# A change to a kernel

A Trainium2 kernel in raw Bass. Each change is traced through the code before it is run; then its result is given, and at the end why.

## The inputs

From the reference program:

~~~python
kernel_name = 'mk_vit_tower_postln_d2_tok_img768_r4_66b065'
~~~

The reference program's inputs, by name, type and shape:

~~~text
x: float32 [32, 3, 84, 84]
L0_tok_conv_w: float32 [192, 3, 16, 16]
L0_tok_conv_b: float32 [192]
L0_tok_pos_table: float32 [1024, 192]
L0_attn_Wq: float32 [192, 48]
L0_attn_Wkv: float32 [192, 384]
L0_attn_Wproj: float32 [192, 192]
L0_attn_bproj: float32 [192]
L0_ffn_Wg: float32 [192, 8]
L0_ffn_W1: float32 [8, 192, 768]
L0_ffn_b1: float32 [8, 768]
L0_ffn_W2: float32 [8, 768, 192]
L0_ffn_b2: float32 [8, 192]
L1_attn_Wq: float32 [192, 384]
L1_attn_Wk: float32 [192, 384]
L1_attn_Wv: float32 [192, 192]
L1_attn_lambda_p: float32 [12, 1, 1]
L1_attn_Wo: float32 [192, 192]
L1_attn_bo: float32 [192]
L1_ffn_Wg: float32 [8, 192]
L1_ffn_bg: float32 [8]
L1_ffn_Wqkv: float32 [576, 192]
L1_ffn_bqkv: float32 [576]
L1_ffn_Wproj: float32 [192, 192]
L1_ffn_bproj: float32 [192]
L1_ffn_A: float32 [8, 16, 192]
L1_ffn_ba: float32 [8, 16]
L1_ffn_Bm: float32 [8, 576, 16]
L1_ffn_bb: float32 [8, 576]
~~~

## The kernel

This version passes the check below. Parts that the changes do not touch are left out, as marked.

~~~python
from contextlib import ExitStack
import concourse.bass as bass
from concourse import mybir
F32 = mybir.dt.float32
F32R = mybir.dt.float32r
BF16 = mybir.dt.bfloat16
I32 = mybir.dt.int32
ALU = mybir.AluOpType
ACT = mybir.ActivationFunctionType
AX = mybir.AxisListType
B, CIN, IMG, PATCH = 32, 3, 84, 16
SIDE = 32
NB = IMG // PATCH
N = NB * NB
T = B * N
C = 192
CA, CB = 128, C - 128
KP = CIN * PATCH * PATCH
KCH = KP // 128
TT = (T + 127) // 128
TP = TT * 128
PAIRS = (TT + 1) // 2
IG = 4
G = B // IG
# ... lines 25 to 27 left out
E, HID = 8, 768
HC = HID // 128
TOPK = 2
PICKS = TOPK * TT
# ... lines 32 to 40 stand in the diff
KV = 2 * C
WC = 256
H1, D1 = 12, 16
# ... lines 44 to 47 left out
MOEC = [("tri", 128), ("every", 128), ("iota128", 128), ("ids", 3 * PICKS), ("thr", THR), ("before", (E + 1) * E), ("over", E),
        ("iota_blk", NBLK), ("spare_row", NBLK)]
EXACT = 3 * 128 + 3 * PICKS
# ... lines 51 to 55 left out
def rows(t):
    return min(128, T - 128 * t)
def view(ap, dims):
    return bass.AP(tensor=ap.tensor, offset=ap.offset, ap=[list(ap.ap[0])] + [list(d) for d in dims])
def build(nc, io):
    with ExitStack() as ctx:
        def sb(name, shape, dt=F32, scope=ctx):
            return scope.enter_context(nc.sbuf_tensor(name, shape, dt))
        def sem(name):
            return ctx.enter_context(nc.semaphore(name))
        ps = ctx.enter_context(nc.psum_tensor("ps", [128, 8, 512], F32))
        consts = sb("consts", [128, sum(w for _, w in CONSTS)])
        w0a, w0b = (sb(n, [r, sum(w for _, w in cols)]) for n, r, cols in (("w0a", 128, W0A), ("w0b", CB + 1, W0B)))
        w1a, w1b = (sb(n, [r, sum(w for _, w in cols)]) for n, r, cols in (("w1a", 128, W1A), ("w1b", 104, W1B)))
        def col(pack, cols, name, r0=0, r1=None):
            at = 0
            for n, width in cols:
                if n == name:
                    return pack[r0:r1 if r1 else pack.shape[0], at:at + width]
# ... lines 75 to 79 left out
        moec = sb("moec", [128, sum(w for _, w in MOEC)])
        moec_h = sb("moec_h", [128, EXACT], BF16)
        tri, every, iota128, ids = (col(moec_h, MOEC[:4], n) for n in ("tri", "every", "iota128", "ids"))
        thresholds, before, over_base = (col(moec, MOEC, n) for n in ("thr", "before", "over"))
        iota_blk, spare_row = (col(moec, MOEC, n) for n in ("iota_blk", "spare_row"))
# ... lines 85 to 88 left out
        b2r = col(w0b, W0B, "b2", 0, E)
# ... lines 90 to 93 left out
        at_a, at_b = (sum(w for _, w in cols[:k]) for cols, k in ((W1A, 5), (W1B, 4)))
# ... lines 95 to 101 left out
        x_tok = sb("x_tok", [128, TT, C])
# ... lines 103 to 107 left out
        xa = sb("xa", [CA, TP])
        xb = sb("xb", [CB + 1, TP])
        xpa = sb("xpa", [CA, 32 * B])
        xpb = sb("xpb", [104, 32 * B])
        gate_w = sb("gate_w", [128, 8, G, E])
# ... lines 113 to 118 stand in the diff
        k0 = sb("k0", [128, G, H0, 32], scope=early)
        v0 = sb("v0", [128, 4, H0, IG, D0], scope=early)
        q0 = sb("q0", [128, 2, 2, B // 2, N], scope=early)
# ... lines 122 to 126 left out
        pat_lo = sb("pat_lo", [128, 2, CA + T], F32R, scope=early)
        early.close()
        late = ExitStack()
        v_bd = sb("v_bd", [128, B, 3, 64], scope=late)
        p1 = sb("p1", [128, 2, 3, HQ, 32], scope=late)
# ... lines 132 to 141 stand in the diff
        sb("beside_wqk", [128, 2336], scope=late)
        qT = sb("qT", [128, 3, 2, HALF + 8], scope=late)
# ... lines 144 to 151 stand in the diff
            pos = sb("pos", [128, 2, N], scope=first)
            wkv_hi = sb("wkv_hi", [128, 2, KV], F32R, scope=first)
            wkv_lo = sb("wkv_lo", [128, 2, KV], F32R, scope=first)
            warm = sb("warm", [128, 128], scope=first)
# ... lines 156 to 161 stand in the diff
        over_at = sb("over_at", [128, E + 1], scope=ffn)
# ... lines 163 to 169 stand in the diff
        in_row = sb("in_row", [128, PICKS, 128], BF16, scope=ffn)
        in_blk = sb("in_blk", [128, PICKS, NBLK], BF16, scope=ffn)
        blk_ids = sb("blk_ids", [128, PICKS, NBLK, 3], BF16, scope=ffn)
        found = sb("found", [128, NBLK, 3], scope=ffn)
        from_at = sb("from_at", [128, NBLK], scope=ffn)
        blk_cmp = sb("blk_cmp", [128, NDYN, E], scope=ffn)
        blk_sum = sb("blk_sum", [128, NDYN], scope=ffn)
        blk_expert = sb("blk_expert", [128, NDYN], I32, scope=ffn)
        unused = sb("unused", [128, NBLK], scope=ffn)
        from_row = sb("from_row", [128, NBLK], I32, scope=ffn)
# ... lines 180 to 186 stand in the diff
        ffn.close()
        k_bd = sb("k_bd", [128, 3, HQ, T])
        x_hi = sb("x_hi", [CA, T], F32R)
        x_lo = sb("x_lo", [CA, T], F32R)
        xt_hi = sb("xt_hi", [128, T], F32R)
        xt_lo = sb("xt_lo", [128, T], F32R)
        v_f = sb("v_f", [128, G, C])
        hw_tok = sb("hw_tok", [128, G, 128])
        p1T = sb("p1T", [128, 2, 3, 128])
        oa = sb("oa", [CA, T])
# ... lines 197 to 201 left out
        w_in = [sem(f"w_in{b}") for b in range(WBUF)]
        rows_out = sem("rows_out")
        gathered = [sem(f"gathered{b}") for b in range(XBUF)]
        scattered = [sem(f"scattered{b}") for b in range(YBUF)]
        y2_in = [sem(f"y2_in{p}") for p in range(PAIRS)]
        out_sent = sem("out_sent")
        pool_set = sem("pool_set")
        vbd_zero = sem("vbd_zero")
# ... lines 210 to 212 left out
        chunk_done, conv_done = sem("chunk_done"), sem("conv_done")
# ... lines 214 to 219 left out
        kv_ready = sem("kv_ready")
# ... lines 221 to 228 left out
        proj_ready = sem("proj_ready")
# ... lines 230 to 233 left out
        x_cast, x_split, x_twice = sem("x_cast"), sem("x_split"), sem("x_twice")
        logits_ready, logits_read = sem("logits_ready"), sem("logits_read")
        shift_ready, gexp_ready, gates_ready = sem("shift_ready"), sem("gexp_ready"), sem("gates_ready")
        gT_ready, gT_done = sem("gT_ready"), sem("gT_done")
        gT_dve = sem("gT_dve")
        picks_ready, ranks_ready = sem("picks_ready"), sem("ranks_ready")
        onehot_ready, ids_ready = sem("onehot_ready"), sem("ids_ready")
        from_ready, to_ready, expert_ready = sem("from_ready"), sem("to_ready"), sem("expert_ready")
# ... lines 242 to 248 stand in the diff
        ch_act, ch_dve = sem("ch_act"), sem("ch_dve")
        v_ready, v_flat, v_placed = sem("v_ready"), sem("v_flat"), sem("v_placed")
        e_scaled = sem("e_scaled")
# ... lines 252 to 256 left out
        def wait(eng, s, value):
            if not isinstance(value, int) or value > 0:
                eng.wait_ge(s, value)
        X_BANK = [6, 7, 0, 1]
        TURN = {2: 0, 3: 1}
        def tok_bank(first, t):
            return ps[0:rows(t), first + t // 2, (t % 2) * C:(t % 2) * C + C]
        def spread(dst, src, j):
            whole = 512 // N
            cut = 512 - whole * N
            if j == 0:
                return [(view(dst[:, 0:1], [[32, whole], [1, N]]), view(src[:, 0:1], [[N, whole], [1, N]])),
                        (dst[:, 32 * whole:32 * whole + cut], src[:, whole * N:512])]
            rest = N - cut
            return [(dst[:, 32 * whole + cut:32 * whole + N], src[:, 0:rest]),
                    (view(dst[:, 32 * (whole + 1):32 * (whole + 1) + 1], [[32, B - whole - 1], [1, N]]),
                     view(src[:, rest:rest + 1], [[N, B - whole - 1], [1, N]]))]
        def dense(x):
            return x.rearrange("p (b n) -> p b n", n=N)
        def unpadded(x):
            return view(x[:, 0:1], [[32, B], [1, N]])
# ... lines 278 to 284 left out
        def images(x, n):
            return view(x[:, 32 * HALF_IMG * n:32 * HALF_IMG * n + 1], [[32, HALF_IMG], [1, N]])
        def tokens(x, n):
            return x[:, HALF * n:HALF * n + HALF].rearrange("p (b t) -> p b t", t=N)
        def adapter_out(g):
            return ps[:, HA_BANK[g], (128 + E) * (g % 3):(128 + E) * (g % 3) + 128 + E]
# ... lines 291 to 300 stand in the diff
            return (q0[rr, par, a, 8 * n:8 * n + 8, :],
                    view(ps[rr, 6 + n, N * par:N * par + 1], [[2 * N, 8], [1, N]]))
        def slotted(x, n):
            return view(x[:, 16 * B * n:16 * B * n + 1], [[32, B // 2], [1, N]])
        def dense_half(x, n):
            return view(x[:, HALF * n:HALF * n + 1], [[N, B // 2], [1, N]])
        def round_of(r):
            return ps[:, r, 0:16 * D0].rearrange("p (k e) -> p k e", e=D0)
        def keys0(g, r0, r1):
            return k0[r0:r1, g, :, 0:D0], ps[r0:r1, 4 + g % 2, 0:C].rearrange("p (h e) -> p h e", e=D0)
# ... lines 311 to 313 left out
        def reorder(h, half):
            pairs = []
            for rr in range(4):
# ... lines 317 to 321 left out
                pairs.append((view(dst, [[16 * N, 2], [2 * N, B // 4], [1, count]]),
                              view(src, [[512, 2], [2 * N, B // 4], [4, count]])))
# ... lines 324 to 331 left out
        def _(sp):
            def load(dst, src, s):
                sp.dma_start(dst, src).then_inc(s, 16)
                return 16
            for k in range(KCH):
                load(pat[:, k, :], io["pat"][128 * k:128 * k + 128, :], patch_in[k])
                if k == 1:
                    load(pos_t[:, :, :], io["pos_t"].rearrange("p (s n) -> p s n", s=2), pos_in)
            load(w0a[:, :], io["w0a"], w0_in)
            load(w0b[:, :], io["w0b"], w0_in)
# ... lines 342 to 362 stand in the diff
                e = sp.value_load(blk_expert[0:1, j - E:j - E + 1], min_val=0, max_val=E - 1)
                load_block(j, e)
            for b in range(YBUF):
                sp.wait_ge(scattered[b], 16 * len(range(b, NBLK, YBUF)))
            for p in range(PAIRS):
                t0, t1 = 2 * p, min(2 * p + 2, TT)
                n = rows(t0)
                for k in range(TOPK):
                    r0 = T * k + 128 * t0
                    load(y2[0:n, t0:t1, k, :], io["y_rows"][r0:r0 + n * (t1 - t0), :].rearrange("(t p) c -> p t c", p=n), y2_in[p])
            for t in range(TT):
                sp.wait_ge(x_ready, 3 * TT + t + 1)
                load(io["out"][128 * t:128 * t + rows(t), :], x_tok[0:rows(t), t, :], out_sent)
            sp.wait_ge(out_sent, 16 * TT)
        @block.gpsimd
        def _(pool):
            count = {}
            def fill(ap, value, s):
                pool.memset(ap, value).then_inc(s, 1)
                count[s] = count.get(s, 0) + 1
                pool.wait_ge(s, count[s])
            fill(xpb[:, :], 0.0, pool_set)
            fill(xpb[CB:CB + 1, :], 1.0, pool_set)
            fill(x0_hi[:, :].bitcast(F32), 0.0, pool_set)
            fill(x0_lo[:, :].bitcast(F32), 0.0, pool_set)
            fill(x0_tail[:, :].bitcast(F32), 0.0, pool_set)
            fill(k0[:, :, :, D0:32], 0.0, pool_set)
            fill(v0[:, :, :, :, :], 0.0, pool_set)
            fill(q0[:, :, :, :, :], 0.0, pool_set)
            fill(a0[:, :, :, :, :, D0:32], 0.0, pool_set)
            fill(o0[:, :], 1.0, pool_set)
            fill(xa[:, T:TP], 0.0, pool_set)
            fill(xb[0:CB, T:TP], 0.0, pool_set)
            fill(mv[:, :, :], 1.0, pool_set)
            fill(neg_half[:, :], -0.5, pool_set)
            fill(xb[CB:CB + 1, :], 1.0, pool_set)
# ... lines 399 to 412 left out
            for r in range(3):
                pool.wait_ge(inv_ready, r + 1)
                wait(pool, a0T_ready, r - 1)
# ... lines 416 to 420 left out
            def rsqrt(layer):
                for pair in range(PAIRS):
                    ts = slice(2 * pair, min(2 * pair + 2, TT))
                    pool.wait_ge(veps_ready, PAIRS * layer + pair + 1)
# ... lines 425 to 431 stand in the diff
            fill(ob[CB:CB + 1, :], 1.0, vbd_zero)
            fill(hwT[:, :], 0.0, vbd_zero)
            fill(lam[:, :, :, :], 1.0, vbd_zero)
            fill(xpa[:, :], 0.0, vbd_zero)
            fill(xpb[0:CB, :], 0.0, vbd_zero)
# ... lines 437 to 442 left out
            def gather(j):
                b = j % XBUF
                if j >= XBUF:
                    pool.wait_ge(xs_turned, j - XBUF + 1)
                pool.indirect_dma_start(xs[:, b, :], None, io["x_rows"], bass.IndirectOffsetOnAxis(from_row[:, j:j + 1], 0)).then_inc(gathered[b], 16)
            def scatter(j):
                b = j % YBUF
                pool.wait_ge(ys_done, j + 1)
                pool.indirect_dma_start(io["y_rows"], bass.IndirectOffsetOnAxis(to_row[:, j:j + 1], 0), ys[:, b, :], None).then_inc(scattered[b], 16)
            pool.wait_ge(rows_out, 16 * PAIRS)
            pool.wait_ge(from_ready, 1)
            for j in range(XBUF):
                gather(j)
            pool.wait_ge(to_ready, 1)
            for j in range(NBLK):
                if j + XBUF < NBLK:
                    gather(j + XBUF)
# ... lines 460 to 466 stand in the diff
            def low_parts(n):
                pool.wait_ge(x_cast, 3 * n + 1)
# ... lines 469 to 475 left out
            def place_values(call, n, first, last):
                pool.wait_ge(v_flat, 4 * call + 2 * n + 2)
                if call:
                    pool.wait_ge(o1_ready, G)
                pool.wait_ge(x_split, 2 * n + 2)
                for k in range(first, last):
                    i, h = k // HQ, k % HQ
                    src = view(v_f[32 * i:32 * i + 32, 4 * n, 16 * h:16 * h + 1], [[C, 4], [64, 3], [1, 16]])
                    dst = view(v_bd[32 * h:32 * h + 32, 4 * n * IG + i, 0, 16 * h:16 * h + 1], [[IG * C, 4], [64, 3], [1, 16]])
                    pool.tensor_copy(dst, src).then_inc(v_placed, 1)
                    pool.wait_ge(v_placed, 32 * call + 16 * n + k + 1)
            def add_sets(g):
# ... lines 488 to 491 left out
                pool.tensor_tensor(p1[:, g % 2, 0:2, :, 0:N], blk[:, :, 0], blk[:, :, 1], ALU.add)
                pool.tensor_tensor(p1[:, g % 2, 2, :, 0:N], blk[:, 0, 2], blk[:, 1, 2], ALU.add).then_inc(p1_ready, 1)
# ... lines 494 to 517 left out
        def _(pe):
            def keep_busy(bank, n, width=128):
                for _ in range(n):
                    pe.matmul(ps[:, bank, 0:width], ident, w1a[:, 0:width] if width > 128 else ident, start=True, stop=True)
            def to_channels(layer, first, tiles):
                for t in tiles:
# ... lines 524 to 535 left out
                    pe.transpose(ps[0:CB, first + 2 + t // 4, at:at + n], x_tok[0:n, t, CA:C], ident[0:n, 0:n]).then_inc(xT_ready, 1)
# ... lines 537 to 541 left out
            for k in range(KCH):
# ... lines 543 to 553 left out
                for n in range(2):
# ... lines 555 to 558 left out
                    if final:
                        mm.then_inc(conv_done, 1)
# ... lines 561 to 567 left out
            def keys_values(g):
# ... lines 569 to 584 left out
                pe.matmul(out, padded(x0_tail, g), wkv_lo[:, 1, :], start=False, stop=True).then_inc(kv_ready, 1)
# ... lines 586 to 594 left out
            def turn_a0(r):
# ... lines 596 to 599 left out
                pe.wait_ge(kv_act, G)
                pe.wait_ge(kv_dve, G)
                wait(pe, a0T_done, r - 1)
# ... lines 603 to 623 left out
            def project0(t):
# ... lines 625 to 628 left out
                mm.then_inc(proj_ready, 1)
# ... lines 630 to 660 left out
            def turn_pair(p):
                if p == 0:
                    keep_busy(1, 2)
                for t in range(2 * p, min(2 * p + 2, TT)):
                    n, at = rows(t), 128 * (t % 2)
                    pe.wait_ge(x_ready, t + 1)
                    pe.transpose(ps[:, X_BANK[p], at:at + n], x_tok[0:n, t, 0:CA], ident[0:n, 0:n])
                    mm = pe.transpose(ps[:, X_BANK[p], 256 + at:256 + at + n], x_tok[0:n, t, CB:C], ident[0:n, 0:n])
                mm.then_inc(x_turned, 1)
                if p < PAIRS - 1:
                    keep_busy(1, 2)
            def logits(p):
                pe.wait_ge(xab_done, p + 1)
                for t in range(2 * p, min(2 * p + 2, TT)):
                    cols = slice(128 * t, 128 * t + 128)
# ... lines 676 to 678 left out
            for p in range(PAIRS):
# ... lines 680 to 682 left out
            logits(PAIRS - 1).then_inc(logits_ready, 1)
            pe.wait_ge(wlate_in, 32)
            keep_busy(3, 3, 384)
            pe.wait_ge(moec_cast, 1)
            pe.wait_ge(picks_ready, 1)
            for t in range(TT - 1):
                pe.matmul(ps[:, 5, E * (t + 1):E * (TT + 1)].rearrange("p (t e) -> p t e", e=E), every, view(pick_mask[:, t, :], [[0, TT - t], [1, E]]),
                          start=(t == 0), stop=False, skip_group_check=True)
            pe.matmul(ps[:, 5, 0:E * (TT - 1)], tri, pick_mask[:, 0:TT - 1, :], start=False, stop=False, skip_group_check=True)
            n = rows(TT - 1)
            pe.matmul(ps[:, 5, E * (TT - 1):E * TT], tri[0:n, :], pick_mask[0:n, TT - 1, :], start=False, stop=False, skip_group_check=True)
            pe.matmul(ps[:, 5, E * TT:E * (TT + 1)], every[0:n, :], pick_mask[0:n, TT - 1, :], start=False, stop=True, skip_group_check=True).then_inc(ranks_ready, 1)
            pe.wait_ge(gates_ready, 1)
            for t in range(TT):
# ... lines 697 to 703 stand in the diff
                n = rows(i % TT)
                mm = pe.matmul(ps[:, 6, 0:3 * NBLK], in_row[0:n, i, :], blk_ids[0:n, i, :, :].rearrange("p b v -> p (b v)"), start=(i == 0), stop=(i == PICKS - 1))
            mm.then_inc(ids_ready, 1)
# ... lines 707 to 744 stand in the diff
            block_in(0)
            for j in range(NBLK):
                if j + 2 < NBLK:
                    turn_rows(j + 2)
# ... lines 749 to 756 stand in the diff
                    out = ps[:, V_BANKS[call][n][(g % 4) // 2], 256 * (g % 2):256 * (g % 2) + C]
                    x, w = terms[k]
                    mm = pe.matmul(out, padded(x, g), w, start=(k == 0 and g % 2 == 0), stop=(k == len(terms) - 1), skip_group_check=True)
                return mm
            def scores(call, g, slots):
                if g >= 2:
                    pe.wait_ge(s1_shifted, G * call + g - 1)
                for bank, slot, row, stack in slots:
                    for i in range(IG):
# ... lines 766 to 768 left out
                        mm = pe.matmul(ps[32 * i:32 * i + 32, 2 * (g % 2) + bank, 4 * N * slot:4 * N * slot + 4 * N],
                                       qT[row:row + 64, stack, g // 4, at:at + 32], keys, start=True, stop=True)
                mm.then_inc(s1_ready, 1)
            def turn(call, g):
                n = G * call + g
# ... lines 774 to 779 left out
            def times_v(call, g):
                n = G * call + g
# ... lines 782 to 793 left out
            def project(call, t, wa, wb):
                pe.wait_ge(o1_done, G * call + last_group(t) + 1)
                if t >= 4 and t % 2 == 0:
                    pe.wait_ge(summed, PAIRS * (1 + call) + t // 2 - 1)
                cols = slice(128 * t, 128 * t + rows(t))
                out = ps[0:rows(t), PROJ_BANKS[t // 2], (t % 2) * C:(t % 2) * C + C]
                pe.matmul(out, oa[:, cols], wa, start=True, stop=False)
                pe.matmul(out, ob[:, cols], wb, start=False, stop=True).then_inc(proj_ready, 1)
            def late_steps(call, slots, wa, wb):
                for step in range(4, G + 3):
                    if step < G + 2:
                        keep_busy(2 * (step % 2), 1, 384)
                    if step < G:
# ... lines 807 to 809 left out
                    if step <= G + 1:
# ... lines 811 to 815 left out
                for t in range(TT):
                    if last_group(t) + 4 > G + 2:
                        project(call, t, wa, wb)
            to_channels(2, 4, range(4))
            pe.wait_ge(wlate_in, 32)
            pe.wait_ge(ch_act, 2)
# ... lines 822 to 828 stand in the diff
                at = (2 * C if kind == "k" else 0) + 128 * stack
                cols, tok = slice(at, at + 128), slice(n * HALF, n * HALF + HALF)
                out = ps[:, QK_BANKS[n][job], 0:HALF]
# ... lines 832 to 884 left out
            adapters(range(4, G)).then_inc(logits_ready, 1)
# ... lines 886 to 944 left out
        def _(act):
# ... lines 946 to 966 left out
            def tail_out(n):
                act.wait_ge(conv_done, n + 1)
# ... lines 969 to 975 left out
            def kv_out(g):
                act.wait_ge(kv_ready, g + 1)
# ... lines 978 to 987 left out
            def exp0(r):
                act.wait_ge(s0_shifted, r + 1)
                wait(act, a0_ready, r - 1)
# ... lines 991 to 1026 left out
            copy(moec_h[:, :], moec[:, 0:EXACT]).then_inc(moec_cast, 1)
            for p in range(PAIRS):
# ... lines 1029 to 1038 left out
            copy(wqk_tail[0:CB, :], wqk1b).then_inc(wqk_cast, 1)
            act.wait_ge(gT_ready, 1)
            copy(gatesT[:, 0:512], ps[0:E, 0, 0:512])
# ... lines 1042 to 1051 stand in the diff
                if first == 4:
                    act.wait_ge(xT_ready, 4)
                else:
# ... lines 1055 to 1080 left out
            def exp_out(call, g):
                act.wait_ge(s1_shifted, G * call + g + 1)
# ... lines 1083 to 1086 left out
            def p1T_out(call, g):
                act.wait_ge(p1T_ready, G * call + g + 1)
                if g >= 2 or call:
                    act.wait_ge(o1_ready, G * call + g - 1)
                copy(p1T[:, g % 2, :, :], ps[:, 4, 0:384]).then_inc(p1T_done, 1)
            def o_out(call, g):
                act.wait_ge(o1_ready, G * call + g + 1)
# ... lines 1094 to 1170 left out
        def _(dve):
# ... lines 1172 to 1179 left out
            for k in range(KCH):
# ... lines 1181 to 1184 left out
                dve.tensor_tensor(lo[:, 0:CA], pat[:, k, 0:CA], hi[:, 0:CA].bitcast(F32), ALU.subtract).then_inc(pat_low, 1)
                dve.tensor_tensor(hi[:, C:WC], pat[:, k, CA:C], hi[:, CA:C].bitcast(F32), ALU.subtract).then_inc(pat_low, 1)
# ... lines 1187 to 1190 left out
                if k == 3:
                    dve.wait_ge(pos_in, 16)
                    for s, m in ((0, CA), (1, CB)):
                        dve.tensor_scalar(pos[0:m, s, :], pos_t[0:m, s, 0:N], pos_t[0:m, s, N:N + 1], None, ALU.add).then_inc(pos_ready, 1)
# ... lines 1195 to 1198 left out
            def x0_out(n):
# ... lines 1200 to 1202 left out
                dve.wait_ge(conv_done, n + 1)
                dve.tensor_tensor(dense0(xpa[:, tok]), dense0(ps[:, n, 0:HALF]), again(CA, 0), ALU.add).then_inc(x0_done, 1)
# ... lines 1205 to 1207 left out
                dve.tensor_tensor(dense0(xpb[0:CB, tok]), dense0(xpb[0:CB, tok]), again(CB, 1), ALU.add).then_inc(tail_summed, 1)
                dve.wait_ge(tail_summed, n + 1)
                dve.tensor_tensor(xpb[0:CB, tok], xpb[0:CB, tok], ps[0:CB, 2 + n, 0:HALF], ALU.add).then_inc(x0_done, 1)
# ... lines 1211 to 1240 left out
            def kv_out(g):
                dve.wait_ge(kv_ready, g + 1)
# ... lines 1243 to 1277 left out
            def stats_of(layer, pair, first, res):
                t0, t1 = 2 * pair, min(2 * pair + 2, TT)
# ... lines 1280 to 1289 left out
                elif layer == 0:
                    dve.wait_ge(proj_ready, t1)
                else:
                    dve.wait_ge(proj_ready, (layer - (layer > 1)) * TT + t1)
                    dve.tensor_tensor(h_tok[0:n, t0:t1, :], ps[0:n, first, 0:(t1 - t0) * C].rearrange("p (t c) -> p t c", c=C),
                                      res[0:n, t0:t1, :], ALU.add).then_inc(summed, 1)
                if layer:
                    dve.wait_ge(summed, PAIRS * (layer - 1) + pair + 1)
# ... lines 1298 to 1303 left out
                dve.tensor_scalar(veps[:, t0:t1], mv[:, t0:t1, 1], EPS, None, ALU.add).then_inc(veps_ready, 1)
            def normalized(layer, pair):
                dve.wait_ge(rstd_ready, PAIRS * layer + pair + 1)
# ... lines 1307 to 1318 left out
            def gating(n, factor, src):
# ... lines 1320 to 1342 left out
                if n == 0:
                    dve.tensor_tensor(pick_mask[:, :, :], W(3), W(4), ALU.add).then_inc(picks_ready, 1)
# ... lines 1345 to 1355 left out
            link(dve.tensor_tensor(over_cmp[:, :].rearrange("p (e m) -> p e m", m=THR), over(totals, THR), view(thresholds, [[0, E], [1, THR]]), ALU.is_gt))
            link(dve.tensor_reduce(over_count[:, :], over_cmp[:, :].rearrange("p (e m) -> p e m", m=THR), AX.X, ALU.add))
            link(dve.tensor_tensor(over_part[:, :, :], view(over_count[:, :], [[0, E + 1], [1, E]]), before.rearrange("p (i n) -> p i n", i=E + 1), ALU.mult))
            link(dve.tensor_reduce(over_at[:, :], over_part[:, :, :], AX.X, ALU.add))
            link(dve.scalar_tensor_tensor(over_to[:, :], over_at[:, 0:E], 128.0, over_base, ALU.mult, ALU.add))
            link(dve.scalar_tensor_tensor(places[:, 0], rank, 128.0, view(over_to[:, :], [[0, TT], [1, E]]), ALU.is_ge, ALU.mult))
            link(dve.tensor_tensor(places[:, 1], rank, places[:, 0], ALU.add))
            link(dve.tensor_tensor(picked[:, :, :, :], hot, view(places[:, 1, 0, 0:1], [[0, TOPK], [1, TT * E]]).rearrange("p k (t e) -> p k t e", e=E), ALU.mult))
            link(dve.tensor_reduce(pick_at[:, 0, :].rearrange("p (k t) -> p k t", k=TOPK), picked[:, :, :, :], AX.X, ALU.add))
            first_e = gate_s[:, 2:4, 0:TT]
            link(dve.scalar_tensor_tensor(slots[:, 0, :].rearrange("p (k t) -> p k t", k=TOPK), first_e, 128.0,
                                          pick_at[:, 0, :].rearrange("p (k t) -> p k t", k=TOPK), ALU.mult, ALU.add))
            link(dve.tensor_scalar(slots[:, 1, :], slots[:, 0, :], 7, None, ALU.arith_shift_right))
            link(dve.scalar_tensor_tensor(slot_row[:, :], slots[:, 1, :], -128.0, slots[:, 0, :], ALU.mult, ALU.add))
            link(dve.tensor_tensor(in_blk[:, :, :], over(slots[:, 1, :], NBLK), view(iota_blk, [[0, PICKS], [1, NBLK]]), ALU.is_equal))
            dve.tensor_tensor(blk_ids[:, :, :, :], over(in_blk[:, :, :], 3), view(ids, [[3, PICKS], [0, NBLK], [1, 3]]), ALU.mult)
            for k in range(TOPK):
                part = slice(TT * k, TT * k + TT)
                dve.tensor_tensor(in_row[:, part, :], over(slot_row[:, part], 128), view(iota128, [[0, TT], [1, 128]]), ALU.is_equal).then_inc(onehot_ready, 1)
            link(dve.tensor_tensor(picked[:, :, :, :], hot, view(gates[:, 0, 0:1], [[0, TOPK], [1, TT * E]]).rearrange("p k (t e) -> p k t e", e=E), ALU.mult))
            dve.tensor_reduce(pick_at[:, 1, :].rearrange("p (k t) -> p k t", k=TOPK), picked[:, :, :, :], AX.X, ALU.add)
            dve.wait_ge(ids_ready, 1)
            link(dve.tensor_copy(found[:, :, :], ps[:, 6, 0:3 * NBLK].rearrange("p (b v) -> p b v", v=3)))
            link(dve.scalar_tensor_tensor(from_at[:, :], found[:, :, 0], -1.0, found[:, :, 1], ALU.add, ALU.add))
            dve.tensor_scalar(from_row[:, :], from_at[:, :], 0.0, None, ALU.max).then_inc(from_ready, 1)
            link(dve.scalar_tensor_tensor(unused[:, :], found[:, :, 0], 0.0, spare_row, ALU.is_equal, ALU.mult))
            link(dve.tensor_tensor(unused[:, :], unused[:, :], found[:, :, 0], ALU.add))
            dve.scalar_tensor_tensor(to_row[:, :], unused[:, :], -1.0, found[:, :, 2], ALU.add, ALU.add).then_inc(to_ready, 1)
# ... lines 1384 to 1413 stand in the diff
                dve.tensor_tensor(k_bd[:, stack, :, n * HALF:n * HALF + HALF], view(src, [[0, HQ], [1, HALF]]),
                                  over(head_mask1[:, :], HALF), ALU.mult).then_inc(qk_dve, 1)
            dve.wait_ge(qk_ready, 1)
# ... lines 1417 to 1421 left out
            for out, in_ in spread(xpb[0:CB], ps[0:CB, 7, :], 1):
                ins = dve.tensor_copy(out, in_)
            ins.then_inc(ch_dve, 1)
# ... lines 1425 to 1431 stand in the diff
                def shift(g):
                    n = G * call + g
                    dve.wait_ge(s1_ready, n + 1)
                    first = 2 * (g % 2)
                    if two_sets:
                        parts = [(0, 24, view(ps[:, first, 0:1], [[512, 2], [N, 12], [1, N]]))]
                    else:
                        parts = [(0, 8, view(ps[:, first, 0:1], [[N, 8], [1, N]])), (8, 12, view(ps[:, first + 1, 0:1], [[N, 4], [1, N]]))]
# ... lines 1440 to 1450 left out
                def norm(g):
                    n = G * call + g
# ... lines 1453 to 1456 left out
                    link(dve.tensor_reduce(total, e, AX.X, ALU.add))
# ... lines 1458 to 1462 left out
                    else:
                        dve.wait_ge(p1T_ready, n - 1)
                        dve.tensor_tensor(view(p[:, 0, 0, 0:1], [[256, 2], [32, HQ], [1, N]]),
# ... lines 1466 to 1497 left out
def kernel(**inputs):
# ... lines 1499 to 1513 left out
    def pack(rows, cols, parts):
        out = np.zeros((rows, sum(w for _, w in cols)), np.float32)
        c = 0
        for name, width in cols:
            for r, v in parts[name]:
                out[r:r + v.shape[0], c:c + width] = v
            c += width
        return out
    wq0 = np.zeros((C, 2, 2, 32), np.float32)
    wq0[:, :, :, :D0] = a["L0_attn_Wq"].reshape(C, 1, 2, D0)
    wp0 = np.zeros((4, 32, 2, C), np.float32)
    wp0[:, :D0] = a["L0_attn_Wproj"].reshape(2, 4, D0, C).transpose(1, 2, 0, 3)
    wp0[0, D0, 0] = a["L0_attn_bproj"]
    full = {
        "wkv0": a["L0_attn_Wkv"], "wq0": wq0.reshape(C, 128), "wg0": a["L0_ffn_Wg"],
        "wq1": stacked(a["L1_attn_Wq"]), "wk1": stacked(a["L1_attn_Wk"]), "wv1": a["L1_attn_Wv"],
        "wo1": a["L1_attn_Wo"], "wg2": a["L1_ffn_Wg"].T, "wa2": a["L1_ffn_A"].reshape(E * R, C).T,
        "wqkv": cut(a["L1_ffn_Wqkv"].T), "wp2": a["L1_ffn_Wproj"].T,
    }
    bias = {"wo1": a["L1_attn_bo"], "wg2": a["L1_ffn_bg"], "wa2": a["L1_ffn_ba"].reshape(-1),
            "wqkv": cut(a["L1_ffn_bqkv"]), "wp2": a["L1_ffn_bproj"]}
    top = {k: [(0, v[:CA])] for k, v in full.items()}
    low = {k: [(0, v[CA:])] + ([(CB, bias[k][None])] if k in bias else []) for k, v in full.items()}
    top["wp0"] = [(0, wp0.reshape(128, 2 * C))]
    top["lam"] = [(0, np.broadcast_to(a["L1_attn_lambda_p"].reshape(1, H1), (128, H1)))]
    top["wbm"] = [(0, cut(a["L1_ffn_Bm"].transpose(0, 2, 1).reshape(E * R, 3 * C)))]
    low["b2"] = [(0, a["L0_ffn_b2"])]
    low["wqkv"].append((96, cut(a["L1_ffn_bb"])))
    consts = {
        "ident": [(0, np.eye(128))],
        "mask1": [(0, row[:, None] % 64 // D1 == np.arange(HQ)[None, :])],
        "iota8": [(0, np.tile(np.arange(E) - E, (128, 1)))],
    }
    everywhere = lambda v: [(0, np.broadcast_to(np.asarray(v, np.float32).reshape(1, -1), (128, np.size(v))))]
    e_of, blk = np.arange(E), np.arange(NBLK)
    first_id = np.concatenate([T * k + 128 * np.arange(TT) for k in range(TOPK)])
    moec = {
        "tri": [(0, row[:, None] < row[None, :])], "every": [(0, np.ones((128, 128)))],
        "iota128": everywhere(row), "thr": everywhere(128 * np.arange(1, THR + 1)),
        "before": everywhere(e_of[None, :] < np.arange(E + 1)[:, None]),
        "over": everywhere(128 * (E - 1 - e_of)), "iota_blk": everywhere(blk - E),
        "ids": [(0, np.stack([np.broadcast_to(row[:, None] + 1, (128, PICKS)), np.broadcast_to(first_id % T, (128, PICKS)),
                              np.broadcast_to(first_id, (128, PICKS))], axis=-1).reshape(128, -1))],
# ... lines 1557 to 1564 stand in the diff
        pos_t[s, :m, :N], pos_t[s, :m, N] = pos.T[part], a["L0_tok_conv_b"][part]
    arrays = {
        "pat": np.concatenate([a["L0_tok_conv_w"].reshape(C, KP).T, x.transpose(1, 3, 5, 0, 2, 4).reshape(KP, T)], axis=1),
        "pos_t": pos_t.transpose(1, 0, 2).reshape(128, 2 * (N + 1)),
# ... lines 1569 to 1575 stand in the diff
    for name, v in arrays.items():
        feed[f"in_{name}"] = np.ascontiguousarray(v)
        io[name] = nc.dram_tensor(f"in_{name}", v.shape, F32, kind="ExternalInput").ap()
    io["x_rows"] = nc.dram_tensor("x_rows", (T, C), F32).ap()
    io["y_rows"] = nc.dram_tensor("y_rows", (TOPK * T + 128 * NBLK, C), F32).ap()
    io["out"] = nc.dram_tensor("out", (T, C), F32, kind="ExternalOutput").ap()
    build(nc, io)
    r = run(nc, [feed], core_ids=[0])
    return r.results[0]["out"].reshape(B, N, C)
~~~

## The check

Each version is built for the chip and then run in the instruction-level simulator with its race detector on. The run must end, and the outputs must be finite and agree with the reference within bounds. A version can fail by a data race, a semaphore race, a deadlock, NaN or inf, wrong values, a read of memory that it has not written, or a refusal by the build. The simulator fills memory that was never written with NaN and refuses most reads of bytes that still belong to an earlier tile.

## Change 1, to the kernel above

~~~diff
--- before.py
+++ after.py
@@ -32,9 +32,11 @@
 NBLK = (TOPK * T - E) // 128 + E
 NDYN = NBLK - E
 THR = (T - 1) // 128
-WBUF, XBUF, YBUF = 4, 4, 3
-TAILR = 80
-WCOLS = HID + HC * C
+WBUF, XBUF, YBUF = 7, 4, 3
+TAIL_AT, OUT_AT = HID, HID + HID // 2
+B1_AT = OUT_AT + HC * C
+WCOLS = B1_AT + 16
+HALF_HC = HC // 2
 H0, D0 = 8, 24
 HG0 = H0 // 2
 CH = HG0 * D0
@@ -113,6 +115,7 @@
         gate_s = sb("gate_s", [128, 6, G])
         gates = sb("gates", [128, G, E])
         gatesT = sb("gatesT", [E, T])
+        pick_at = sb("pick_at", [128, 2, PICKS])
         s0 = view(h_tok[:, 0, 0:1], [[16 * D0, 2], [D0, 16], [1, D0]])
         e0 = view(x_tok[:, 0, 0:1], [[16 * D0, 2], [D0, 16], [1, D0]])
         early = ExitStack()
@@ -132,10 +135,12 @@
         ob = sb("ob", [CB + 1, T], scope=late)
         hwT = sb("hwT", [128, 32 * B], scope=late)
         with ExitStack() as moe:
-            sb("below_wqk", [128, 2624], scope=moe)
+            w1t_low = sb("w1t_low", [128, 1, WCOLS], scope=moe)
+            sb("below_wqk", [128, 2624 - WCOLS], scope=moe)
             wqk_hi = sb("wqk_hi", [128, 4 * C], F32R, scope=moe)
             wqk_lo = sb("wqk_lo", [128, 4 * C], F32R, scope=moe)
             wqk_tail = sb("wqk_tail", [128, 4 * C], F32R, scope=moe)
+            w1t_mid = sb("w1t_mid", [128, 1, WCOLS], scope=moe)
         s1 = sb("s1", [128, 2, 24, N], scope=late)
         e1 = sb("e1", [128, 2, 24, N], scope=late)
         st1 = sb("st1", [128, 2, 4, 24], scope=late)
@@ -144,8 +149,7 @@
         late.close()
         sb("region_one", [128, 16120])
         ffn = ExitStack()
-        w1t = sb("w1t", [128, WBUF, WCOLS], scope=ffn)
-        w1u = sb("w1u", [TAILR, WBUF, HID], scope=ffn)
+        w1t = sb("w1t", [128, 4, WCOLS], scope=ffn)
         with ExitStack() as first:
             pat = sb("pat", [128, KCH, C + T], scope=first)
             pos_t = sb("pos_t", [128, 2, N + 1], scope=first)
@@ -156,6 +160,7 @@
             x0_hi = sb("x0_hi", [CA, 32 * B], F32R, scope=first)
             x0_lo = sb("x0_lo", [CA, 32 * B], F32R, scope=first)
             x0_tail = sb("x0_tail", [128, 32 * B], F32R, scope=first)
+        w1t_top = sb("w1t_top", [128, 1, WCOLS], scope=ffn)
         over_cmp = sb("over_cmp", [128, E * THR], scope=ffn)
         over_count = sb("over_count", [128, E], scope=ffn)
         over_part = sb("over_part", [128, E + 1, E], scope=ffn)
@@ -163,7 +168,6 @@
         over_to = sb("over_to", [128, E], scope=ffn)
         places = sb("places", [128, 2, TT, E], scope=ffn)
         picked = sb("picked", [128, TOPK, TT, E], scope=ffn)
-        pick_at = sb("pick_at", [128, 2, PICKS], scope=ffn)
         pick_mask = sb("pick_mask", [128, TT, E], BF16, scope=ffn)
         slots = sb("slots", [128, 2, PICKS], I32, scope=ffn)
         slot_row = sb("slot_row", [128, PICKS], BF16, scope=ffn)
@@ -180,7 +184,7 @@
         to_row = sb("to_row", [128, NBLK], I32, scope=ffn)
         xs = sb("xs", [128, XBUF, C], scope=ffn)
         xga = sb("xga", [CA, 2, 128], scope=ffn)
-        xgb = sb("xgb", [CB + 1, 2, 128], scope=ffn)
+        xgb = sb("xgb", [128, 2, 128], scope=ffn)
         hid = sb("hid", [128, 2, HID], scope=ffn)
         ys = sb("ys", [128, YBUF, C], scope=ffn)
         y2 = sb("y2", [128, TT, TOPK, C], scope=ffn)
@@ -242,7 +246,8 @@
         moec_cast, x_turned, xab_done = sem("moec_cast"), sem("x_turned"), sem("xab_done")
         xs_turned, xg_done = sem("xs_turned"), sem("xg_done")
         z_ready, hid_done = sem("z_ready"), sem("hid_done")
-        y_ready, ys_done, b2_done = sem("y_ready"), sem("ys_done"), sem("b2_done")
+        y_ready, ys_done = sem("y_ready"), sem("ys_done")
+        b2_ready, b2_done = sem("b2_ready"), sem("b2_done")
         y2_half = sem("y2_half")
         wqk_cast, wqk_split = sem("wqk_cast"), sem("wqk_split")
         lam_ready = sem("lam_ready")
@@ -291,10 +296,12 @@
         def z_bank(j):
             return 2 * (j % 2)
         XT_BANK, Y_BANK = [4, 5], [6, 7]
-        B2_AFTER = {1 + p: p for p in range(PAIRS)}
-        def y_uses(j):
-            return j + sum(b < j for b in B2_AFTER)
-        Y_ENDS = {y_uses(j): (ys_done, j + 1) for j in range(NBLK)} | {y_uses(j) + 1: (b2_done, p + 1) for j, p in B2_AFTER.items()}
+        BIAS_BANK = [0, 1, 2, 7]
+        def weights(j):
+            b = j % WBUF
+            return w1t[:, b, :] if b < 4 else [w1t_mid, w1t_top, w1t_low][b - 4][:, 0, :]
+        def hidden_out(j, k):
+            return ps[:, z_bank(j) + k // HALF_HC, 128 * (k % HALF_HC):128 * (k % HALF_HC) + 128]
         def queries_out(quad, n):
             par, a = quad // 2, quad % 2
             rr = slice(32 * quad, 32 * quad + 32)
@@ -342,21 +349,23 @@
             load(consts[:, :], io["consts"], const_in)
             load(moec[:, :], io["moec"], moec_in)
             def load_block(j, e):
-                b = j % WBUF
                 if j >= WBUF:
-                    sp.wait_ge(y_ready, y_uses(j - WBUF) + 1)
-                load(w1t[:, b, :], io["wt"][e], w_in[b])
-                load(w1u[:, b, :], io["wu"][e], w_in[b])
-            for j in range(WBUF):
+                    sp.wait_ge(y_ready, j - WBUF + 1)
+                load(weights(j), io["wt"][e], w_in[j % WBUF])
+            for j in range(4):
                 load_block(j, j)
             load(w1a[:, :], io["w1a"], wlate_in)
             load(w1b[:, :], io["w1b"], wlate_in)
+            sp.wait_ge(conv_done, 2)
+            load_block(4, 4)
+            load_block(5, 5)
             for p in range(PAIRS):
                 t0, t1 = 2 * p, min(2 * p + 2, TT)
                 sp.wait_ge(x_ready, t1)
                 n = rows(t0)
                 load(io["x_rows"][128 * t0:128 * t0 + n * (t1 - t0), :].rearrange("(t p) c -> p t c", p=n), x_tok[0:n, t0:t1, :], rows_out)
-            for j in range(WBUF, E):
+            sp.wait_ge(proj_ready, TT)
+            for j in range(6, E):
                 load_block(j, j)
             sp.wait_ge(expert_ready, 1)
             for j in range(E, NBLK):
@@ -425,7 +434,6 @@
                     pool.tensor_tensor(rstd[:, ts], veps[:, ts], neg_half[:, ts], ALU.pow).then_inc(rstd_ready, 1)
                     pool.wait_ge(rstd_ready, PAIRS * layer + pair + 1)
             rsqrt(0)
-            fill(xgb[CB:CB + 1, :, :], 1.0, vbd_zero)
             pool.wait_ge(proj_ready, TT)
             fill(v_bd[:, :, :, :], 0.0, vbd_zero)
             fill(p1[:, :, :, :, N:32], 0.0, vbd_zero)
@@ -460,7 +468,7 @@
                 scatter(j)
                 if j == 3:
                     split_wqk()
-            pool.wait_ge(y_ready, y_uses(NBLK - 1) + 1)
+            pool.wait_ge(y_ready, NBLK)
             fill(qT[:, :, :, HALF:HALF + 8], 0.0, vbd_zero)
             fill(xt_lo[CB:128, :].bitcast(F32), 0.0, vbd_zero)
             rsqrt(1)
@@ -697,7 +705,15 @@
                 n = rows(t)
                 mm = pe.transpose(ps[0:E, t // 4, 128 * (t % 4):128 * (t % 4) + n], gates[0:n, t, :], ident[0:n, 0:n])
             mm.then_inc(gT_ready, 1)
-            keep_busy(3, 5, 384)
+            def bias_out(p):
+                for t in range(2 * p, min(2 * p + 2, TT)):
+                    mm = pe.matmul(ps[0:rows(t), BIAS_BANK[p], C * (t % 2):C * (t % 2) + C], gatesT[:, 128 * t:128 * t + rows(t)], b2r,
+                                   start=(t % 2 == 0), stop=True, skip_group_check=True)
+                mm.then_inc(b2_ready, 1)
+            keep_busy(3, 1, 384)
+            pe.wait_ge(gT_done, 1)
+            for p in range(PAIRS):
+                bias_out(p)
             for i in range(PICKS):
                 if i % TT == 0:
                     pe.wait_ge(onehot_ready, i // TT + 1)
@@ -707,38 +723,34 @@
             keep_busy(3, 4, 384)
             def turn_rows(j):
                 pe.wait_ge(gathered[j % XBUF], 16 * (j // XBUF + 1))
-                wait(pe, xg_done, 2 * (j - 1))
+                wait(pe, xg_done, 3 * (j - 1))
                 bank = XT_BANK[j % 2]
                 pe.transpose(ps[:, bank, 0:128], xs[:, j % XBUF, 0:CA], ident)
                 pe.transpose(ps[0:CB, bank, 128:256], xs[:, j % XBUF, CA:C], ident).then_inc(xs_turned, 1)
             def block_in(j):
-                b = j % WBUF
-                pe.wait_ge(xg_done, 2 * (j + 1))
-                pe.wait_ge(w_in[b], 32 * (j // WBUF + 1))
-                if j == 0:
-                    pe.wait_ge(gT_done, 1)
+                w = weights(j)
+                pe.wait_ge(xg_done, 3 * (j + 1))
+                pe.wait_ge(w_in[j % WBUF], 16 * (j // WBUF + 1))
+                if j < 2:
+                    pe.wait_ge(b2_done, PAIRS)
                 wait(pe, hid_done, j - 1)
                 for k in range(HC):
-                    out = ps[:, z_bank(j) + k // 4, 128 * (k % 4):128 * (k % 4) + 128]
-                    pe.matmul(out, w1t[:, b, 128 * k:128 * k + 128], xga[:, j % 2, :], start=True, stop=False)
-                    mm = pe.matmul(out, w1u[0:CB + 1, b, 128 * k:128 * k + 128], xgb[:, j % 2, :], start=False, stop=True)
+                    pe.matmul(hidden_out(j, k), w[:, 128 * k:128 * k + 128], xga[:, j % 2, :],
+                              start=(k % HALF_HC == 0), stop=False, skip_group_check=True)
+                for k in range(HALF_HC):
+                    tail = slice(TAIL_AT + 128 * k, TAIL_AT + 128 * k + 128)
+                    pe.matmul(hidden_out(j, k), w[0:CB, tail], xgb[0:CB, j % 2, :], start=False, stop=True, skip_group_check=True)
+                    mm = pe.matmul(hidden_out(j, HALF_HC + k), w[CB:128, tail], xgb[CB:128, j % 2, :], start=False, stop=True, skip_group_check=True)
                 mm.then_inc(z_ready, 1)
             def block_out(j):
-                b, use = j % WBUF, y_uses(j)
+                w = weights(j)
                 pe.wait_ge(hid_done, j + 1)
                 if j == 0:
                     pe.wait_ge(from_ready, 1)
-                if use >= 2:
-                    pe.wait_ge(*Y_ENDS[use - 2])
+                wait(pe, ys_done, j - 1)
                 for k in range(HC):
-                    mm = pe.matmul(ps[:, Y_BANK[use % 2], 0:C], hid[:, j % 2, 128 * k:128 * k + 128], w1t[:, b, HID + C * k:HID + C * k + C],
+                    mm = pe.matmul(ps[:, Y_BANK[j % 2], 0:C], hid[:, j % 2, 128 * k:128 * k + 128], w[:, OUT_AT + C * k:OUT_AT + C * k + C],
                                    start=(k == 0), stop=(k == HC - 1))
-                mm.then_inc(y_ready, 1)
-            def bias_out(p, use):
-                pe.wait_ge(*Y_ENDS[use - 2])
-                for t in range(2 * p, min(2 * p + 2, TT)):
-                    mm = pe.matmul(ps[0:rows(t), Y_BANK[use % 2], C * (t % 2):C * (t % 2) + C], gatesT[:, 128 * t:128 * t + rows(t)], b2r,
-                                   start=(t % 2 == 0), stop=True, skip_group_check=True)
                 mm.then_inc(y_ready, 1)
             turn_rows(0)
             turn_rows(1)
@@ -749,8 +761,6 @@
                 if j + 1 < NBLK:
                     block_in(j + 1)
                 block_out(j)
-                if j in B2_AFTER:
-                    bias_out(B2_AFTER[j], y_uses(j) + 1)
             keep_busy(2, 10, 384)
             def values(call, n, terms, k):
                 for g in range(4 * n, 4 * n + 4):
@@ -822,7 +832,7 @@
             first_v = [(xpa, wv1a), (xpb[0:CB + 1], wv1b)]
             values(0, 0, first_v, 0)
             values(0, 0, first_v, 1).then_inc(v_ready, 1)
-            pe.wait_ge(vbd_zero, 10)
+            pe.wait_ge(vbd_zero, 9)
             pe.wait_ge(wqk_split, 2)
             def split_job(n, job):
                 kind, stack = QK_ORDER[job]
@@ -1042,10 +1052,10 @@
             copy(gatesT[:, 512:T], ps[0:E, 1, 0:T - 512]).then_inc(gT_done, 1)
             for j in range(NBLK):
                 act.wait_ge(z_ready, j + 1)
-                if j >= 2:
-                    act.wait_ge(y_ready, y_uses(j - 2) + 1)
-                z = view(ps[:, z_bank(j), 0:1], [[1, HID]])
-                act.activation(hid[:, j % 2, :], z, ACT.Relu).then_inc(hid_done, 1)
+                wait(act, y_ready, j - 1)
+                for k in range(HC):
+                    ins = act.activation(hid[:, j % 2, 128 * k:128 * k + 128], hidden_out(j, k), ACT.Relu, bias=weights(j)[:, B1_AT + k:B1_AT + k + 1])
+                ins.then_inc(hid_done, 1)
             act.wait_ge(wlate_in, 32)
             act.activation(lam_exp[:, :], lam_raw[:, :], ACT.Exp).then_inc(lam_ready, 1)
             def channels_out_half(first, last):
@@ -1384,30 +1394,31 @@
             link(dve.tensor_tensor(blk_cmp[:, :, :], view(over_at[:, 1:E + 1], [[0, NDYN], [1, E]]), over(iota_blk[:, E:NBLK], E), ALU.is_le))
             link(dve.tensor_reduce(blk_sum[:, :], blk_cmp[:, :, :], AX.X, ALU.add))
             dve.tensor_scalar(blk_expert[:, :], blk_sum[:, :], float(E - 1), None, ALU.min).then_inc(expert_ready, 1)
-            dve.wait_ge(vbd_zero, 1)
+            def add_expert_biases(p):
+                t0, t1 = 2 * p, min(2 * p + 2, TT)
+                n = rows(t0)
+                dve.wait_ge(b2_ready, p + 1)
+                dve.tensor_tensor(x_tok[0:n, t0:t1, :], ps[0:n, BIAS_BANK[p], 0:(t1 - t0) * C].rearrange("p (t c) -> p t c", c=C),
+                                  x_tok[0:n, t0:t1, :], ALU.add).then_inc(b2_done, 1)
+            dve.wait_ge(rows_out, 16 * PAIRS)
+            for p in range(PAIRS):
+                add_expert_biases(p)
             def turned(j):
                 dve.wait_ge(xs_turned, j + 1)
                 wait(dve, z_ready, j - 1)
                 bank = XT_BANK[j % 2]
                 dve.tensor_copy(xga[:, j % 2, :], ps[:, bank, 0:128]).then_inc(xg_done, 1)
-                dve.tensor_copy(xgb[0:CB, j % 2, :], ps[0:CB, bank, 128:256]).then_inc(xg_done, 1)
+                for r0 in (0, CB):
+                    dve.tensor_copy(xgb[r0:r0 + CB, j % 2, :], ps[0:CB, bank, 128:256]).then_inc(xg_done, 1)
             turned(0)
             turned(1)
             for j in range(NBLK):
                 if j + 2 < NBLK:
                     turned(j + 2)
-                use = y_uses(j)
-                dve.wait_ge(y_ready, use + 1)
+                dve.wait_ge(y_ready, j + 1)
                 if j >= YBUF:
                     dve.wait_ge(scattered[j % YBUF], 16 * (j // YBUF))
-                dve.tensor_copy(ys[:, j % YBUF, :], ps[:, Y_BANK[use % 2], 0:C]).then_inc(ys_done, 1)
-                if j in B2_AFTER:
-                    p = B2_AFTER[j]
-                    t0, t1 = 2 * p, min(2 * p + 2, TT)
-                    n = rows(t0)
-                    dve.wait_ge(y_ready, use + 2)
-                    dve.tensor_tensor(x_tok[0:n, t0:t1, :], ps[0:n, Y_BANK[(use + 1) % 2], 0:(t1 - t0) * C].rearrange("p (t c) -> p t c", c=C),
-                                      x_tok[0:n, t0:t1, :], ALU.add).then_inc(b2_done, 1)
+                dve.tensor_copy(ys[:, j % YBUF, :], ps[:, Y_BANK[j % 2], 0:C]).then_inc(ys_done, 1)
             layernorm(1, [0, 1, 2, 3], x_tok)
             def keys_out(bank, stack, n):
                 src = ps[:, bank, 0:HALF]
@@ -1425,7 +1436,7 @@
             dve.wait_ge(qk_ready, 5)
             keys_out(QK_BANKS[0][4], 2, 0)
             dve.wait_ge(lam_ready, 1)
-            dve.wait_ge(vbd_zero, 9)
+            dve.wait_ge(vbd_zero, 5)
             for bank, slot, h in ((0, 1, 0), (1, 1, 4), (1, 2, 8)):
                 link(dve.tensor_scalar(lam[:, bank, slot, :], lam_exp[:, h:h + HQ], -1.0, None, ALU.mult))
             def attention(call, two_sets):
@@ -1557,8 +1568,10 @@
         "spare_row": [(0, TOPK * T + 1 + 128 * blk[None, :] + row[:, None])],
     }
     w1, w2 = a["L0_ffn_W1"], a["L0_ffn_W2"]
-    wt = np.concatenate([w1[:, :CA], w2.reshape(E, HC, 128, C).transpose(0, 2, 1, 3).reshape(E, 128, HC * C)], axis=2)
-    wu = np.concatenate([w1[:, CA:], a["L0_ffn_b1"][:, None], np.zeros((E, TAILR - CB - 1, HID), np.float32)], axis=1)
+    tails = w1[:, CA:].reshape(E, CB, 2, HID // 2).transpose(0, 2, 1, 3).reshape(E, 128, HID // 2)
+    b1 = a["L0_ffn_b1"].reshape(E, HC, 128).transpose(0, 2, 1)
+    wt = np.concatenate([w1[:, :CA], tails, w2.reshape(E, HC, 128, C).transpose(0, 2, 1, 3).reshape(E, 128, HC * C), b1,
+                         np.zeros((E, 128, WCOLS - B1_AT - HC), np.float32)], axis=2)
     pos_t = np.zeros((2, 128, N + 1), np.float32)
     for s, part in ((0, slice(0, CA)), (1, slice(CA, C))):
         m = part.stop - part.start
@@ -1569,7 +1582,7 @@
         "consts": pack(128, CONSTS, consts),
         "w0a": pack(128, W0A, top), "w0b": pack(CB + 1, W0B, low),
         "w1a": pack(128, W1A, top), "w1b": pack(104, W1B, low),
-        "moec": pack(128, MOEC, moec), "wt": wt, "wu": wu,
+        "moec": pack(128, MOEC, moec), "wt": wt,
     }
     nc = bacc.Bacc("TRN2", target_bir_lowering=False, num_devices=1)
     io, feed = {}, {}
~~~

### Trace

**Step 1. The hunks in order.**
- Constants: WBUF becomes 7. TAIL_AT=768, OUT_AT=1152, B1_AT=2304, WCOLS=2320, HALF_HC=3.
- `pick_at` moves to the permanent buffers.
- `w1t_low` and `w1t_mid` join the `moe` scope. `w1t` keeps 4 slots, `w1u` goes, and `w1t_top` sits after `first`. `xgb` has 128 rows.
- New semaphore `b2_ready`; `y_uses` and `Y_ENDS` go; BIAS_BANK=[0,1,2,7]; new `weights` and `hidden_out`.
- SP: one DMA per block, blocks 4 and 5 after `conv_done`, block 6 after `proj_ready`.
- Pool: the `xgb` fill goes, and the `y_ready` wait is NBLK.
- PE: biases move before the ids, two 64-row tails, new counts. ACT: six biased Relus. DVE: biases up front, `xgb` copied twice.
- `vbd_zero` waits 10→9 and 9→5. Host packing of `wt` changes.

**Step 2. Sizes.** N=25, T=800, TT=7, PAIRS=4, HC=6, NBLK=20, PICKS=14. In words per partition, the `first` peak was 7680+3072+10790=21542 and is now 9280+10790=20070. The ffn set ends near 19828. Space shrinks there, and `pick_at` adds 28 words elsewhere.

**Step 3. Where do the new slots lie?** In region one, v_bd 6144, p1 768, ob 800 and hwT 1024 put the moe base at 8736. `w1t_low` is 8736..11056. wqk is 11360..13664. `w1t_mid` is 13664..15984, below 16120. Later `s1` and `e1` lie over low, and `qT` begins at 13664 over mid. `hwT` ends at 8736, so its fill misses low. `split_wqk` and the wqk_tail copy touch only 11360..13664.

**Step 4. Is block 4 loaded over live early data?** SP waits `conv_done` 2. The early set ends with pat_lo (1856 words), and it must end by 16120 because w1t is loaded at once above it. The lines holding a0, o0 and the high half are left out. If the high half (about 2112 words) precedes pat_lo, the pair starts at or below 12152, so mid covers only conv operands or free space. PE is in order, and both final matmuls have then finished. The left-out order cannot be settled here.

**Step 5. Block 5 in `w1t_top`.** It covers ffn words 9280..11600; `pat` covers 9280..15232. ACT and DVE read pat before the conv matmuls that depend on them, so `conv_done` 2 orders the DMA. `pos_t` starts at 15232 and is untouched. This closes.

**Step 6. Block 6 in `w1t_low`.** `sp.wait_ge(proj_ready, TT)` holds until the last layer 0 projection. k0, v0, q0, a0 and o0 all feed it. The pool's v_bd fill over the same early region uses the same wait.

**Step 7. Slot reuse.** Block 7 waits `y_ready` 1, block 13 waits 7, block 19 waits 13. `y_ready` now has only block_out increments. PE waited `hid_done` before block_out, so ACT's bias reads of that slot are also finished. `w_in[b]` gets 16 per block; PE expects 16*(j//7+1): 16 for j=6, 32 for j=7, 48 for j=19. Two DMAs never share a semaphore in flight, since the reload follows PE's use.

**Step 8. Could SP block others?** Row writes need x_ready, which precedes any MoE work. Block 7 needs only block 0's output. expert_ready is incremented before DVE waits for rows_out, and SP issues rows_out before its proj_ready wait. No cycle appears.

**Step 9. Biases.** PE waits `gT_done` 1, so ACT has read banks 0 and 1 before bias_out(0) and (1) overwrite them. Bank 7 held turned x, covered by xab_done. Bank 2's previous user is partly in left-out lines, but gates_ready follows the logits reads. In each bank t even starts and t odd writes disjoint columns with bits clear: overwrite. Pair 3 is t=6, 32 rows, and DVE reads 32 rows and one tile. DVE waits `rows_out` 64 before changing x_tok, so the DRAM copy holds old x. `block_in(0)` and `(1)` wait `b2_done` 4 before banks 0 to 3, and bank 7 first comes at block_out(1), later on PE.

**Step 10. Hidden matmuls.** Starts occur at k=0 and k=3. The Trainium skill's PSUM page says a first matmul clears its bank's bits, so k=1,2,4,5 overwrite and the tails add. Do two row tiles hit one bank? Rows 0..63 write bank z, rows 64..127 write bank z+1, for all three k. They never share a bank, which the skill's warning about row tiles requires. Both operands of each tail start at the same partition, 0 or 64.

**Step 11. Values.** tails is reshaped (64,2,384) to (2,64,384): row 64+c holds hidden 384 onward, matching k=3..5. Column TAIL_AT+128k matches. `b1` transposed gives [128,6], and column B1_AT+k is hidden 128k+p, the partition of hidden_out. OUT_AT+C*k matches w2. Widths sum to 768+384+1152+6+10=2320.

**Step 12. Turning counts.** DVE adds 3 to xg_done per block. turn_rows(2) waits 3, block_in(0) waits 3, block_in(19) waits 60. xgb[64:128] is written from ps[0:64]: one input and 64 lanes on a quadrant boundary. DVE may address PSUM and SBUF with different starts. `turned(2)` waits z_ready 1, which frees slot 0 of both buffers.

**Step 13. Relu.** j=2 waits y_ready 1, so hid slot 0 is free. hid_done rises on the last of six, and ACT is strict FIFO. block_in(2) waits hid_done 1. block_out(2) waits ys_done 1 for bank 6. The last trip, j=19, waits 18 in both places.

**Step 14. `vbd_zero`.** The fills are now v_bd 1, p1 2, ob 3, hwT 4, lam 5, xpa 6, xpb 7, qT 8, xt_lo 9. PE's 9 is the full set; DVE's 5 covers lam, all it changes next.

**Step 15. Reuse after MoE.** Pool fills the qT pads (over mid) and xt_lo (ffn 12000..12800) after y_ready 20. xt_lo now lies over picked, slots and in_row. DVE's uses precede `to_ready`, which pool has awaited, and PE's precede y_ready. `pick_at[:, 1]`, presumably needed late for the weighted sum, was moved out of that range. y2 begins near 17140, above oa's end near 16928. k_bd over w1t and w1t_top is written after qk_ready.

**Step 16. Weighing.** No printed line gives a fault. The riskiest new access is the block 4 DMA into `w1t_mid`, closed by `sp.wait_ge(conv_done, 2)` as far as the early layout can be bounded. The remaining doubt is the left-out buffer order and hidden uses. The forecast is a pass.

Verdict before the run: it passes the check (chance of passing: 82 in 100).

### Result

The version passed the check. It also gave the right result on a Trainium2 chip.

## Why change 1 passed

A near version failed with a data race:

~~~text
RaceCondition: Single-core race (core 0)
WRITE(x_hi) without proper synchronization with prior op READ(pick_at) which is DVE instruction #276, but this WRITE is only synchronized with DVE instructions through #275.
[cut]
~~~

From that version to this one:

~~~diff
--- before.py
+++ after.py
@@ -116,4 +116,5 @@
         gates = sb("gates", [128, G, E])
         gatesT = sb("gatesT", [E, T])
+        pick_at = sb("pick_at", [128, 2, PICKS])
         s0 = view(h_tok[:, 0, 0:1], [[16 * D0, 2], [D0, 16], [1, D0]])
         e0 = view(x_tok[:, 0, 0:1], [[16 * D0, 2], [D0, 16], [1, D0]])
@@ -160,4 +161,5 @@
             x0_lo = sb("x0_lo", [CA, 32 * B], F32R, scope=first)
             x0_tail = sb("x0_tail", [128, 32 * B], F32R, scope=first)
+        w1t_top = sb("w1t_top", [128, 1, WCOLS], scope=ffn)
         over_cmp = sb("over_cmp", [128, E * THR], scope=ffn)
         over_count = sb("over_count", [128, E], scope=ffn)
@@ -167,5 +169,4 @@
         places = sb("places", [128, 2, TT, E], scope=ffn)
         picked = sb("picked", [128, TOPK, TT, E], scope=ffn)
-        pick_at = sb("pick_at", [128, 2, PICKS], scope=ffn)
         pick_mask = sb("pick_mask", [128, TT, E], BF16, scope=ffn)
         slots = sb("slots", [128, 2, PICKS], I32, scope=ffn)
@@ -188,5 +189,4 @@
         ys = sb("ys", [128, YBUF, C], scope=ffn)
         y2 = sb("y2", [128, TT, TOPK, C], scope=ffn)
-        w1t_top = sb("w1t_top", [128, 1, WCOLS], scope=ffn)
         ffn.close()
         k_bd = sb("k_bd", [128, 3, HQ, T])
@@ -359,5 +359,4 @@
             sp.wait_ge(conv_done, 2)
             load_block(4, 4)
-            sp.wait_ge(kv_ready, G)
             load_block(5, 5)
             for p in range(PAIRS):
~~~

The risk is that a late-read buffer shares bytes with a layer 1 buffer. The code has `k_bd`, `x_hi`, `x_lo`, `xt_hi` and `xt_lo` reuse the bytes that `ffn.close()` frees.

In the near version `pick_at` stood in ffn behind a four-slot `w1t` (9280 words) and 369 words of small buffers, so about words 9649 to 9677. `k_bd` takes 9600 words, so `x_hi` covers 9600 to 10400 and lies over it. The message names WRITE(x_hi) against READ(pick_at), DVE instruction #276, with synchronization only through #275. That read is likely a late use of the gate weights in `pick_at[:, 1]`; its lines are left out.

`pick_at = sb("pick_at", [128, 2, PICKS])`, now beside `gatesT` and outside every reused scope, removes the overlap. Moving `w1t_top` ahead of `over_cmp` alone would put `pick_at` at about 11969 to 11997, under `xt_hi` (11200 to 12000) (not run).

The same move puts `w1t_top` over `pat`, words 9280 to 11600, which ACT and DVE read before the conv matmuls that depend on them. So `sp.wait_ge(conv_done, 2)` suffices. In the near version it began near 17536, over `x0_hi`, `x0_lo` and `x0_tail`, hence the extra wait on `kv_ready`.

The deciding rule, that a write must be ordered after an earlier read of shared bytes, comes from the message; the overlap comes from the code.

The trace in hindsight. The forecast was right. Step 15 came nearest to the real risk, but it rested on "presumably needed late" and did not name `x_hi`. Two claims in it are false. It says "xt_lo now lies over picked, slots and in_row": `picked` is at about 11857 to 11969, below `xt_lo` at 12000 to 12800. It says `pick_at` "was moved out of that range": before the change it began near 11121, under `x_lo`, and left in place it would lie under `xt_hi`.

Step 16 ranked the block 4 load as riskiest, and step 4 had left the early layout open. The pass shows no race there in the simulator, and the chip run gave the right result. Steps 4 and 9 rested partly on left-out lines.

To carry over. When weight slots are moved inside reused SBUF scopes, recompute which later buffer covers each small one, and check that its last read is ordered before that buffer's first write, or that it lives outside the scope.
